# A change to a kernel

A Trainium2 kernel in raw Bass. Each change is traced through the code before it is run; then its result is given, and at the end why.

## The inputs

From the reference program:

~~~python
kernel_name = 'mk_adj_ffn_d2_adj_r2_2003b8'
~~~

The reference program's inputs, by name, type and shape:

~~~text
x: float32 [4096, 128]
adj: float32 [4096, 4096]
L0_gnn_gat_W: float32 [3, 128, 128]
L0_gnn_gat_a: float32 [3, 256, 1]
L0_gnn_edge_Wih: float32 [384, 128]
L0_gnn_edge_Whh: float32 [384, 128]
L0_gnn_edge_bih: float32 [384]
L0_gnn_edge_bhh: float32 [384]
L0_gnn_node_Wih: float32 [384, 128]
L0_gnn_node_Whh: float32 [384, 128]
L0_gnn_node_bih: float32 [384]
L0_gnn_node_bhh: float32 [384]
L0_ffn_Wr: float32 [128, 8]
L0_ffn_W1s: float32 [128, 512]
L0_ffn_b1s: float32 [512]
L0_ffn_W2s: float32 [512, 128]
L0_ffn_b2s: float32 [128]
L0_ffn_W1p: float32 [8, 128, 512]
L0_ffn_b1p: float32 [8, 512]
L0_ffn_W2p: float32 [8, 512, 128]
L0_ffn_b2p: float32 [8, 128]
L1_gnn_W1: float32 [128, 16]
L1_gnn_W2: float32 [16, 128, 128]
L1_gnn_b: float32 [16, 128]
L1_ffn_Wg: float32 [128, 8]
L1_ffn_bg: float32 [8]
L1_ffn_bias: float32 [8]
L1_ffn_W1: float32 [8, 128, 256]
L1_ffn_b1: float32 [8, 256]
L1_ffn_W2: float32 [8, 256, 128]
L1_ffn_b2: float32 [8, 128]
~~~

## The kernel

This version passes the check below. Parts that the changes do not touch are left out, as marked.

~~~python
import math
from contextlib import ExitStack
import concourse.bass as bass
from concourse import mybir
F32, BF16, FP16 = mybir.dt.float32, mybir.dt.bfloat16, mybir.dt.float16
I32, I16, F8 = mybir.dt.int32, mybir.dt.int16, mybir.dt.float8e4
BYTES = {F32: 4, BF16: 2, FP16: 2, I32: 4, I16: 2, F8: 1}
ALU = mybir.AluOpType
ACT = mybir.ActivationFunctionType
AX = mybir.AxisListType.X
ROP = bass.bass_isa.ReduceOp
ds = bass.ds
P = 128
N = 4096
NT = N // P
CH = 512
NC = N // CH
HEADS = 3
RB = 1024
NRB = N // RB
HB = 4
TS = 4
AS = 4
AU = 8
MS = 4
TPB = RB // P
LEVEL = 64
KL = 21
STEP = 55.5
SHIFT = 713.0 / 64.0
PART = KL * HEADS
POISON = float(2.0 ** 60)
CLEAN = float(2.0 ** 40)
# ... lines 34 to 36 left out
ROUND = float(1.5 * 2 ** 23)
TINY = 1e-30
EPS = 1e-5
SLOPE = 0.2
K1 = 16
NE = 8
FFN0 = (9, 4)
FFN1 = (8, 2)
C_ID, C_OFF, C_ONE, C_SD, C_SC, C_KK, C_PR, C_SG, C_AV, C_ST, C_END = (
    0, 128, 256, 384, 390, 396, 417, 425, 427, 555, 619)
SCRATCH = "Internal"
STOP = 99
def build(nc, a, out):
    with ExitStack() as ctx:
        base = (nc.sbuf_base + 63) // 64 * 64
        KB = 1024
        small = [base]
        R = base + 6 * KB
        def sb(name, shape, dt, kb=None):
            size = BYTES[dt] * math.prod(shape[1:])
            if kb is None:
                off = small[0]
                small[0] = (off + size + 63) // 64 * 64
                assert small[0] <= R
            else:
                off = R + int(kb * KB)
            return nc.alloc_sbuf_tensor_at(name, shape, dt, offset=off)
        def sem(name):
            return ctx.enter_context(nc.semaphore(name))
        def dram(name, shape, dt):
            return nc.dram_tensor(name, shape, dt, kind=SCRATCH).ap()
        class Chain:
            def __init__(self, eng, s, start=0):
                self.eng, self.s, self.start, self.n = eng, s, start, 0
            def link(self, ins):
                ins.then_inc(self.s, 1)
                self.n += 1
                self.eng.wait_ge(self.s, self.start + self.n)
# ... lines 75 to 90 left out
        xT = sb("xT", [P, N], F32, 0)
# ... lines 92 to 137 left out
        KR = sb("KR", [P, HEADS, N], I16, 100)
        RD = sb("RD", [P, HEADS, RB], F32, 124)
# ... lines 140 to 154 left out
        s1 = sb("s1", [P, NT, NE], F32, 59)
        s2 = sb("s2", [P, NT, NE], F32, 60)
        rs = sb("rs", [P, 8, NT], F32, 61)
        mk8 = sb("mk8", [NE, N], F32, 32)
        fWs = [sb(f"fWs{i}", [P, 18 * KB // 4], F32, 64 + 18 * i) for i in range(2)]
        fB1 = sb("fB1", [P, 36], F32, 100)
        fB2 = sb("fB2", [P, 9], F32, 100.5)
        hTp = [sb(f"hTp{i}", [P, N], BF16, 101 + 8 * i) for i in range(2)]
        hid = [sb(f"hid{i}", [P, CH], F32, 117 + 2 * i) for i in range(HB)]
        mB = sb("mB", [P, 2 * NE, CH], F32, 126)
        yT = [sb(f"yT{i}", [P, CH], F32, 158 + 2 * i) for i in range(2)]
        fW = [[sb(f"fW{i}{j}", [P, 18 * KB // 4], BF16, 162 + 18 * i + 9 * j) for j in range(2)]
              for i in range(2)]
        hidp = [sb(f"hidp{i}", [P, 2, CH], BF16, 64 + 2 * i) for i in range(12)]
        bw2f = sb("bw2f", [P, K1 * P], F32, 64)
        bw2 = [sb(f"bw2{i}", [P, K1 * P], BF16, 72 + 4 * i) for i in range(2)]
        bw1 = sb("bw1", [P, K1], F32, 80)
# ... lines 172 to 184 left out
        psum = ctx.enter_context(nc.psum_tensor("psum", [P, NC, CH], F32))
        flat = psum[:, :, :].rearrange("p b c -> p (b c)")
# ... lines 187 to 191 left out
        mk_d = [dram(f"mk_d{i}", [NE, N], F32) for i in range(2)]
        adj, adj_f = a["adjT"], a["adjT"].rearrange("a b -> (a b)")
        def S(*names):
            return [sem(n) for n in names]
        cst_in, x_in, gat_in, spilled = S("cst_in", "x_in", "gat_in", "spilled")
        dve_steps, dve_lv, dve_ffn0, dve_gru, dve_ffn1 = S("dve_steps", "dve_lv", "dve_ffn0", "dve_gru", "dve_ffn1")
# ... lines 198 to 220 left out
        gbr_ok, g_in, g_ps, g_gate, g_nin, g_tanh, g_new, g_scaled, g_used, dve_upd, seen = S(
            "gbr_ok", "g_in", "g_ps", "g_gate", "g_nin", "g_tanh", "g_new", "g_scaled", "g_used", "dve_upd", "seen")
        r_in, r_ps, r_sel, r_exp, r_tr, r_mk8, r_out = S(
            "r_in", "r_ps", "r_sel", "r_exp", "r_tr", "r_mk8", "r_out")
        up_done, act_done, down_done, y_used = [S(f"{n}_0", f"{n}_1") for n in
                                                ("up_done", "act_done", "down_done", "y_used")]
        hid_hi, hid_lo = [S(f"{n}_0", f"{n}_1") for n in ("hid_hi", "hid_lo")]
        hid_hd, = S("hid_hd")
        fw_hi, fh_hi, f_lo = S("fw_hi", "fh_hi", "f_lo")
        mB_in = [S("mB_in00", "mB_in01"), S("mB_in10", "mB_in11")]
        b_in, b_hi, b_split, b_w_lo, b_ps, b_node, b_node_ok, b_prod_a, b_prod_d, b_half, b_sum, b_x_hi, b_x = S(
            "b_in", "b_hi", "b_split", "b_w_lo", "b_ps", "b_node", "b_node_ok", "b_prod_a", "b_prod_d", "b_half", "b_sum",
            "b_x_hi", "b_x")
        l_in = S("l_in0", "l_in1", "l_in2", "l_in3")
        l_hi, l_lo, l_mm, l_add = S("l_hi", "l_lo", "l_mm", "l_add")
        out_done, = S("out_done")
        def nlast(q):
            return ds(q * CH, CH)
        block = ctx.enter_context(nc.Block())
        @block.sync
        def _(sp):
            sp.dma_start(cst[:, :], a["consts"]).then_inc(cst_in, 16)
            sp.dma_start(xT[:, :], a["xT"]).then_inc(x_in, 16)
            sp.dma_start(gwTt[:, :], a["gatWT"]).then_inc(gat_in, 16)
            sp.dma_start(ga[:, :, :], a["gatA"]).then_inc(gat_in, 16)
# ... lines 246 to 281 left out
            sp.dma_start(KR[:, :, :].rearrange("p i n -> p (i n)"),
                         kr_d.rearrange("i n -> (i n)").partition_broadcast(P)).then_inc(kr_out, 16)
            with sp.Fori(0, nsign) as sg:
                with sp.Fori(0, NT // TS) as i:
# ... lines 286 to 297 left out
            with sp.Fori(0, NRB) as rb:
# ... lines 299 to 309 left out
                for h in range(HEADS):
                    sp.dma_start(RD[:, h, :], rden_d[h:h + 1, ds(rb * RB, RB)]
                                 .rearrange("o n -> (o n)").partition_broadcast(P)).then_inc(rd_in, 16)
            sp.wait_ge(a_lo, NRB * nsign * NT + AS)
            sp.dma_start(xT[:, :], a["xT"]).then_inc(x_in, 16)
            sp.wait_ge(es_out, HEADS * NRB + 1)
            sp.dma_start(dB[:, :], diag_d.partition_broadcast(P)).then_inc(x_in, 16)
            def ffn_loads(k, nE, nF):
                if k == 1:
                    sp.wait_ge(l_mm, NT + 4)
                for name, tile in (("Wr", Wr[:, :]), ("rb", rb2[:, :, :]),
                                   ("W1", fWs[0][:, 0:nE * nF * P]), ("W2", fWs[1][:, 0:nE * nF * P]),
                                   ("B1", fB1[:, 0:nE * nF]), ("B2", fB2[:, 0:nE])):
                    src = a[f"{name}_{k}"]
                    if name == "rb":
                        src = src.rearrange("a e -> (a e)").partition_broadcast(P)
                        tile = rb2[:, :, :].rearrange("p a e -> p (a e)")
                    sp.dma_start(tile, src).then_inc(r_in, 16)
                sp.wait_ge(r_mk8, 4 * k + 1)
                sp.dma_start(mk_d[k][:, 0:2 * CH], mk8[:, 0:2 * CH]).then_inc(r_out, 16)
                sp.wait_ge(r_out, 32 * k + 16)
                def weights(s, q):
                    for e in range(NE):
                        sp.dma_start(mB[:, NE * s + e, :], mk_d[k][e, ds(q * CH, CH)].partition_broadcast(P)
                                     ).then_inc(mB_in[k][s], 16)
                weights(0, 0)
                sp.wait_ge(r_mk8, 4 * k + 4)
                sp.dma_start(mk_d[k][:, 2 * CH:], mk8[:, 2 * CH:]).then_inc(r_out, 16)
                sp.wait_ge(r_out, 32 * k + 32)
                sp.wait_ge(mB_in[k][0], 16 * NE)
                weights(1, 1)
                with sp.Fori(1, NC // 2) as i:
                    for s in range(2):
                        sp.wait_ge(y_used[k], (2 * i + s - 1) * nE + (3, 4)[k])
                        weights(s, 2 * i + s)
            ffn_loads(0, *FFN0)
            sp.wait_ge(dve_ffn0, NC * (2 * NE + 1))
            sp.dma_start(bw2f[:, :], a["b_W2"]).then_inc(b_in, 16)
            sp.dma_start(bw1[:, :], a["b_W1"]).then_inc(b_in, 16)
            sp.dma_start(bw1T[:, :], a["b_W1T"]).then_inc(b_in, 16)
# ... lines 350 to 357 left out
                    sp.wait_ge(l_lo, 4 * i + s - 3)
                    sp.dma_start(A4[s][:, :], adj[ds((4 * i + s) * P, P), :]).then_inc(l_in[s], 16)
            ffn_loads(1, *FFN1)
            sp.wait_ge(dve_ffn1, NC * 2 * NE)
            sp.dma_start(out, xT[:, :]).then_inc(out_done, 16)
            sp.wait_ge(out_done, 16)
            sp.wait_ge(spilled, 48)
        @block.gpsimd
        def _(pool):
# ... lines 367 to 376 left out
            def head_sums(rb):
                pool.wait_ge(es_out, HEADS * rb + HEADS + 1)
                for q in range(rb * RB // CH, (rb + 1) * RB // CH):
                    c = slice(q * CH, (q + 1) * CH)
                    pool.tensor_tensor(esT[:, c], esT[:, c], esP[:, 1, c], ALU.add).then_inc(es_add, 1)
                    pool.wait_ge(es_add, q + 1)
                    pool.tensor_tensor(esT[:, c], esT[:, c], esP[:, 2, c], ALU.add).then_inc(es_ok, 1)
# ... lines 384 to 403 left out
            with pool.Fori(0, NC) as q:
                for s in range(2):
                    n = 2 * q + s
                    pool.wait_ge(g_new, n + 3)
                    pool.sem_inc(seen, 1)
                    pool.tensor_tensor(gU[s][:, :], gU[s][:, :], dB[:, nlast(q)], ALU.mult).then_inc(g_scaled, 1)
                    pool.wait_ge(g_scaled, n + 1)
                    pool.wait_ge(g_used, n + 2)
                    pool.sem_inc(seen, 1)
                    pool.tensor_tensor(xT[:, nlast(q)], xT[:, nlast(q)], gU[s][:, :], ALU.add).then_inc(g_used, 1)
            def bilinear_weights():
                pool.wait_ge(b_hi, 1)
                pool.tensor_tensor(bw2[1][:, :], bw2f[:, :], bw2[0][:, :], ALU.subtract).then_inc(b_w_lo, 1)
                pool.wait_ge(b_hi, 2)
                pool.tensor_tensor(bw1b[1][:, :], bw1[:, :], bw1b[0][:, :], ALU.subtract).then_inc(b_w_lo, 1)
            bilinear_weights()
            def halve(n, s):
                pool.wait_ge(b_prod_a, n + 3)
                pool.wait_ge(b_prod_d, n + 3)
                pool.wait_ge(b_sum, n + 1)
                pool.tensor_tensor(halves[s][:, :, :], prod[s][:, 0:K1 // 2, :], prod[s][:, K1 // 2:, :],
                                   ALU.add).then_inc(b_half, 1)
            def split_x(n, s):
                hi = Xb[0][:, ds(n, 1), :].rearrange("p o f -> p (o f)")
                pool.wait_ge(b_x_hi, n + 1)
                pool.tensor_tensor(Xb[1][:, ds(n, 1), :].rearrange("p o f -> p (o f)"), xf[s][:, :], hi,
                                   ALU.subtract).then_inc(b_x, 1)
# ... lines 431 to 453 left out
        def lt_scalar(act, k, between=lambda: None):
            for q in range(NC):
                act.wait_ge(lt_centred, NC * k + q + 1)
                if q >= 4:
                    act.wait_ge(lt_sum, NC * k + q - 3)
                nc.scalar.activation(sqT[q % 4][:, :], hc[:, q * CH:(q + 1) * CH],
                                     ACT.Square).then_inc(lt_squared, 1)
            between()
            act.wait_ge(ln_var, 3 + k)
            nc.scalar.activation(stat[:, 3, :], stat[:, 2, :], ACT.Sqrt).then_inc(ln_std, 1)
        @block.scalar
        def _(act):
# ... lines 466 to 478 left out
            with act.Fori(0, groups) as g:
# ... lines 480 to 484 left out
                act.wait_ge(lv_all, g + 1)
                nc.scalar.activation(lsum[:, 0:N // 2], flat[:, 0:N // 2], ACT.Copy).then_inc(lv_copied, 1)
            act.wait_ge(frac_ok, 2)
            nc.scalar.activation(pow2[:, :], rem[:, :], ACT.Exp, scale=LEVEL * LN2).then_inc(wm_ok, 1)
# ... lines 489 to 522 left out
            def evacuate(rb):
                act.wait_ge(a_mm, (rb + 1) * nsign * NT + AS)
                nc.scalar.activation(nsT[:, rb * RB:(rb + 1) * RB], flat[:, HEADS * RB:], ACT.Copy).then_inc(ns_out, 1)
                nc.scalar.activation(esP[:, 2, rb * RB:(rb + 1) * RB], flat[:, 2 * RB:HEADS * RB],
                                     ACT.Copy).then_inc(ns_out, 1)
# ... lines 528 to 537 left out
            def gates(n, s):
                act.wait_ge(g_ps, n + 1)
                act.wait_ge(g_new, n + 1)
                nc.scalar.activation(gR[s][:, :], psum[:, 4 * s, :], ACT.Sigmoid,
                                     bias=gbr[:, s, 0:1]).then_inc(g_gate, 1)
                nc.scalar.activation(gZ[s][:, :], psum[:, 4 * s + 1, :], ACT.Sigmoid,
                                     bias=gbr[:, s, 1:2]).then_inc(g_gate, 1)
            def candidate(n, s):
                act.wait_ge(g_nin, n + 3)
                nc.scalar.activation(gM[s][:, :], gM[s][:, :], ACT.Tanh, bias=gruB[:, 2 * s, 2:3]).then_inc(g_tanh, 1)
# ... lines 548 to 554 left out
            candidate(2 * NC - 1, 1)
            def ffn_weights(k, nE, nF):
                act.wait_ge(r_in, 96 * (k + 1))
                for i in range(2):
                    nc.scalar.activation(fW[i][0][:, 0:nE * nF * P], fWs[i][:, 0:nE * nF * P],
                                         ACT.Copy).then_inc(fw_hi, 1)
            def ffn_scalar(k, nE, nF, func):
                for q in range(NC):
                    act.wait_ge(ln_done, 3 + NC * 2 * k + q)
                    nc.scalar.activation(hTp[0][:, q * CH:(q + 1) * CH], hT[:, q * CH:(q + 1) * CH],
                                         ACT.Copy).then_inc(fh_hi, 1)
                act.sem_inc(act_done[k], HB)
                ring = (12, 8)[k]
                def high(q, j):
                    act.wait_ge(act_done[k], q * (nE * nF) + HB + j + 1)
                    act.wait_ge(down_done[k], q * nE + j // nF + 1)
                    nc.scalar.activation(hidp[j % ring][:, 0, :], hid[j % HB][:, :],
                                         ACT.Copy).then_inc(hid_hi[k], 1)
                def hidden(q, j):
                    act.wait_ge(hid_lo[k], q * (nE * nF) + j + 1)
                    act.wait_ge(up_done[k], q * (nE * nF) + j + 1)
                    nc.scalar.activation(hid[j % HB][:, :], psum[:, j % HB, :], func,
                                         bias=fB1[:, j:j + 1]).then_inc(act_done[k], 1)
                    if j % 2:
                        high(q, j - 1)
                        if k == 1:
                            high(q, j)
                for j in range(HB):
                    hidden(0, j)
                act.wait_ge(r_sel, 3 * k + 2)
                nc.scalar.activation(rs[:, 3, :], rs[:, 2, :], ACT.Exp).then_inc(r_exp, 1)
                for b in range(4):
                    act.wait_ge(r_tr, 4 * k + b + 1)
                    half = N // 2 + b % 2 * (N // 4)
                    nc.scalar.activation(mk8[:, b * N // 4:(b + 1) * N // 4], flat[0:NE, half:half + N // 4],
                                         ACT.Copy).then_inc(r_mk8, 1)
                with act.Fori(0, NC - 1) as q:
                    for j in range(HB, nE * nF):
                        hidden(q, j)
                    for j in range(HB):
                        hidden(q + 1, j)
                for j in range(HB, nE * nF):
                    hidden(NC - 1, j)
            ffn_weights(0, *FFN0)
            lt_scalar(act, 0)
            ffn_scalar(0, *FFN0, ACT.Gelu)
            lt_scalar(act, 1)
            act.wait_ge(b_in, 64)
# ... lines 603 to 628 left out
        def ln_tensor(pe):
            for hf in range(2):
                for t in range(16 * hf, 16 * hf + 16):
                    last = nc.tensor.transpose(flat[:, t * P:(t + 1) * P], xT[:, t * P:(t + 1) * P], ident)
                last.then_inc(ln_turned, 1)
            for hf in range(2):
                pe.wait_ge(ln_normed, hf + 1)
                for t in range(16 * hf, 16 * hf + 16):
                    last = nc.tensor.transpose(flat[:, t * P:(t + 1) * P], hn[:, t, :], ident)
                last.then_inc(ln_back, 1)
        def lt_tensor(pe, k):
            for q in range(NC):
                if k == 0:
                    pe.wait_ge(g_nin, 2 * NC + (1 if q < 4 else 2))
                    pe.wait_ge(g_used, 2 * q + 4)
                if k == 2:
                    pe.wait_ge(l_add, q + 1)
                nc.tensor.matmul(psum[:, q, :], mean, xT[:, q * CH:(q + 1) * CH], start=True,
                                 stop=True).then_inc(lt_mean, 1)
            for q in range(NC):
                pe.wait_ge(lt_squared, NC * k + q + 1)
                for t in range(4):
                    last = nc.tensor.matmul(psum[:, 0, 4 * q + t:4 * q + t + 1], sqT[q % 4][:, t * P:(t + 1) * P],
                                            mean[:, 0:1], start=(q == 0 and t == 0), stop=True,
                                            skip_group_check=True)
                last.then_inc(lt_sum, 1)
            pe.wait_ge(ln_normed, 3 + k)
            for t in range(NT):
                last = nc.tensor.transpose(flat[:, t * P:(t + 1) * P], stat[:, 4, t:t + 1].to_broadcast([P, P]),
                                           ident)
                if t % 4 == 3:
                    last.then_inc(ln_back, 1)
        @block.tensor
        def _(pe):
# ... lines 663 to 681 left out
            def sums(mask, uv, done):
                for t in range(NT):
                    last = nc.tensor.matmul(psum[:, t // 16, 18 * (t % 16):18 * (t % 16) + 18],
                                            mask(t * P, P), uv,
                                            start=False, stop=False, skip_group_check=True)
                last.then_inc(done, 1)
# ... lines 688 to 703 left out
            def levels(mask, w, done):
                for q in range(NC):
                    last = nc.tensor.matmul(psum[:, q, :], w,
                                            mask(q * CH, CH), start=False, stop=False,
                                            skip_group_check=True)
                last.then_inc(done, 1)
# ... lines 710 to 776 left out
            with pe.Fori(0, NC) as q:
                for s in range(2):
# ... lines 779 to 783 left out
                    for g in range(2):
                        nc.tensor.matmul(psum[:, 4 * s + g, :], gruW[:, 2 * s, g * P:(g + 1) * P], src,
                                         start=True, stop=False)
                        nc.tensor.matmul(psum[:, 4 * s + g, :], gruW[:, 2 * s + 1, g * P:(g + 1) * P], hh,
                                         start=False, stop=True)
                    nc.tensor.matmul(psum[:, 4 * s + 2, :], gruW[:, 2 * s, 2 * P:], src, start=True, stop=True)
                    nc.tensor.matmul(psum[:, 4 * s + 3, :], gruW[:, 2 * s + 1, 2 * P:], hh, start=True,
                                     stop=True).then_inc(g_ps, 1)
            def ffn_tensor(k, nE, nF):
                ring, dn, lag = (12, 8)[k], (3, 4)[k], (1, 2)[k]
                pe.wait_ge(r_in, 96 * (k + 1))
                for t in range(NT):
                    if t % 4 == 0:
                        pe.wait_ge(ln_done, 3 + NC * 2 * k + t // 4)
                    last = nc.tensor.matmul(psum[:, 0, NE * t:NE * t + NE], hT[:, t * P:(t + 1) * P], Wr[:, :],
                                            start=(t == 0), stop=True, skip_group_check=True)
                last.then_inc(r_ps, 1)
                pe.sem_inc(down_done[k], ring // nF)
                pe.wait_ge(f_lo, (NC + 2) * (k + 1))
                parts = ((0, 0), (0, 1), (1, 0))
                def up(q, e):
                    for f in range(nF):
                        j = e * nF + f
                        pe.wait_ge(act_done[k], q * (nE * nF) + j + 1)
                        for w, (x, y) in enumerate(parts):
                            last = nc.tensor.matmul(psum[:, j % HB, :], fW[0][x][:, j * P:(j + 1) * P],
                                                    hTp[y][:, nlast(q)], start=(w == 0), stop=(w == 2))
                        last.then_inc(up_done[k], 1)
                def down(q, e):
                    pe.wait_ge(hid_lo[k], q * (nE * nF) + HB + (e + 1) * nF)
                    pe.wait_ge(y_used[k], q * nE + e + 1)
                    for f in range(nF):
                        j = e * nF + f
                        for w, (x, y) in enumerate(parts):
                            last = nc.tensor.matmul(psum[:, HB + e % dn, :], fW[1][x][:, j * P:(j + 1) * P],
                                                    hidp[j % ring][:, y, :], start=(f == 0 and w == 0),
                                                    stop=(f == nF - 1 and w == 2))
                    last.then_inc(down_done[k], 1)
                pe.wait_ge(r_sel, 3 * k + 1)
                for e in range(lag):
                    up(0, e)
                pe.wait_ge(r_sel, 3 * k + 3)
                for t in range(NT):
                    if t in (16, 24):
                        pe.wait_ge(r_mk8, 4 * k + t // 8 - 1)
                    last = nc.tensor.transpose(flat[0:NE, N // 2 + t % 16 * P:N // 2 + t % 16 * P + P],
                                               s1[:, t, :], ident)
                    if t % 8 == 7:
                        last.then_inc(r_tr, 1)
                pe.wait_ge(r_mk8, 4 * k + 4)
                with pe.Fori(0, NC - 1) as q:
                    for e in range(nE):
                        up(q + (e + lag) // nE, (e + lag) % nE)
                        down(q, e)
                for e in range(nE):
                    if e + lag < nE:
                        up(NC - 1, e + lag)
                    down(NC - 1, e)
            lt_tensor(pe, 0)
            ffn_tensor(0, *FFN0)
            pe.wait_ge(y_used[0], NC * FFN0[0] + 3)
            pe.wait_ge(dve_ffn0, NC * (2 * NE + 1))
            lt_tensor(pe, 1)
            pe.wait_ge(b_w_lo, 2)
            for t in range(NT):
# ... lines 849 to 892 left out
        def _(dve):
            V = nc.vector
            c = Chain(dve, dve_steps)
            def inverse_root(t):
                c.link(V.reciprocal(stat[:, 4, t], stat[:, 3, t]))
                c.link(V.tensor_tensor(stat[:, 5, t], stat[:, 4, t], stat[:, 4, t], ALU.mult))
                c.link(V.tensor_tensor(stat[:, 5, t], stat[:, 5, t], stat[:, 2, t], ALU.mult))
                c.link(V.tensor_scalar(stat[:, 5, t], stat[:, 5, t], -0.5, 1.5, ALU.mult, ALU.add))
                return V.tensor_tensor(stat[:, 4, t], stat[:, 4, t], stat[:, 5, t], ALU.mult)
            def ln_vector():
# ... lines 903 to 911 left out
                for hf in range(2):
# ... lines 913 to 920 left out
                    V.tensor_tensor(hn[:, t, :], hn[:, t, :], stat[:, 4, t].unsqueeze(2).to_broadcast([P, 16, P]),
                                    ALU.mult).then_inc(ln_normed, 1)
            def low_weights(k, nE, nF):
                for i in range(2):
                    dve.wait_ge(fw_hi, 2 * k + i + 1)
                    V.tensor_tensor(fW[i][1][:, 0:nE * nF * P], fWs[i][:, 0:nE * nF * P],
                                    fW[i][0][:, 0:nE * nF * P], ALU.subtract).then_inc(f_lo, 1)
            def lt_vector(k, between=lambda: None):
                for q in range(NC):
                    xq = slice(q * CH, (q + 1) * CH)
                    dve.wait_ge(lt_mean, NC * k + q + 1)
                    V.tensor_tensor(hc[:, xq], xT[:, xq], psum[:, q, :], ALU.subtract).then_inc(lt_centred, 1)
                between()
                dve.wait_ge(lt_sum, NC * (k + 1))
                V.tensor_scalar(stat[:, 2, :], psum[:, 0, 0:NT], EPS, None, ALU.add).then_inc(ln_var, 1)
                dve.wait_ge(ln_std, 3 + k)
                inverse_root(slice(0, NT)).then_inc(ln_normed, 1)
                for q in range(NC):
                    xq = slice(q * CH, (q + 1) * CH)
                    dve.wait_ge(ln_back, 3 + NC * k + q)
                    V.tensor_tensor(hT[:, xq], hc[:, xq], psum[:, q, :], ALU.mult).then_inc(ln_done, 1)
            dve.wait_ge(cst_in, 16)
            c.link(V.memset(zero[:, :], 0.0))
# ... lines 944 to 960 left out
            for n in range(NT):
# ... lines 962 to 966 left out
                V.tensor_scalar(keep[:, n * N:(n + 1) * N], Ar[s][:, :], 0.0, None, ALU.is_gt,
                                saturate=False).then_inc(m_mask, 1)
            dve.wait_ge(m_neg, NT)
            V.tensor_reduce(sm[:, 9:10], negs[:, :], AX, ALU.add).then_inc(neg_rows, 1)
# ... lines 971 to 1028 left out
            LVSTEPS = 8
            dve.sem_inc(ly_mask, 1)
            dve.sem_inc(lv_ind, 1)
            def level_weights(l, sg, cap, exp, nexp, last):
# ... lines 1033 to 1041 left out
                W = lvW[:, :, :].rearrange("p (t h) k -> p t (h k)", h=HEADS)
                U = lvU[:, :, :].rearrange("p (t h) k -> p t (h k)", h=HEADS)
                PZ = lvP[:, :, :].rearrange("p (t h) k -> p t (h k)", h=HEADS)
# ... lines 1045 to 1047 left out
            with dve.Fori(0, groups) as g:
# ... lines 1049 to 1067 left out
                dve.wait_ge(lv_sel, g + 1)
                V.tensor_tensor(acc6[:, :], acc6[:, :], flat[0:6, :], ALU.add).then_inc(lv_ind, 1)
                dve.wait_ge(lv_ind, 3 * g + 4)
                assert l.n == LVSTEPS, l.n
# ... lines 1072 to 1081 left out
                def scaled(t, s):
                    dve.wait_ge(t_ps, sg * NT + t + 1)
                    dve.wait_ge(t_lo, sg * NT + t + 1)
                    V.scalar_tensor_tensor(
                        out=tf[s][:, 0:HEADS, :], in0=psum[:, s, 0:HEADS * P].rearrange("p (h f) -> p h f", f=P),
                        scalar=sgn[:, ds(sg, 1)],
                        in1=wm[:, ds((sg * NT + t) * HEADS, HEADS)].unsqueeze(2).to_broadcast([P, HEADS, P]),
                        op0=ALU.mult, op1=ALU.mult).then_inc(t_mul, 1)
                def low(t, s):
                    dve.wait_ge(t_hi, sg * NT + t + 1)
                    V.tensor_tensor(tb[s][:, :, 1, :], tf[s][:, :, :], tb[s][:, :, 0, :],
                                    ALU.subtract).then_inc(t_lo, 1)
# ... lines 1094 to 1110 left out
            def weighted_parts(rb, m, s):
                n = rb * nsign * NT + AU * m + s
                dve.wait_ge(a_hi, n + 1)
                dve.wait_ge(a_mm, n + 1)
                V.tensor_tensor(Alo[s % AS][:, :], Ab[s % AS][:, :], Ahi[s % AS][:, :], ALU.subtract).then_inc(a_lo, 1)
                dve.wait_ge(a_s, n + 1)
                dve.wait_ge(a_mm, n + 3)
                V.tensor_tensor(ph[s % 2][:, :, :], ss[s % 2][:, :, :],
                                Ahi[s % AS][:, :].unsqueeze(1).to_broadcast([P, HEADS, RB]), ALU.mult).then_inc(a_ph, 1)
                dve.wait_ge(a_lo, n + AS + 1)
                V.tensor_tensor(pl[s % 2][:, :, :], ss[s % 2][:, :, :],
                                Alo[s % AS][:, :].unsqueeze(1).to_broadcast([P, HEADS, RB]), ALU.mult).then_inc(a_pl, 1)
            def evacuate(rb):
                dve.wait_ge(a_mm, (rb + 1) * nsign * NT + AS)
                dve.wait_ge(rd_in, rb * 48 + 48)
                c_rb = slice(rb * RB, (rb + 1) * RB)
                for h in range(2):
                    V.tensor_tensor(esP[:, h, c_rb], flat[:, h * RB:(h + 1) * RB], RD[:, h, :],
                                    ALU.mult).then_inc(es_out, 1)
                dve.wait_ge(ns_out, 2 * rb + 2)
                V.tensor_tensor(esP[:, 2, c_rb], esP[:, 2, c_rb], RD[:, 2, :], ALU.mult).then_inc(es_out, 1)
# ... lines 1132 to 1146 left out
            def reset(q, s, n):
                gc = Chain(dve, dve_gru, n)
                dve.wait_ge(g_new, n + 1)
                dve.wait_ge(g_gate, n * 2 + 2)
                gc.link(V.scalar_tensor_tensor(out=gM[s][:, :], in0=psum[:, 4 * s + 3, :],
                                               scalar=gruB[:, 2 * s + 1, 2:3], in1=gR[s][:, :], op0=ALU.add,
                                               op1=ALU.mult))
                V.tensor_tensor(gM[s][:, :], gM[s][:, :], psum[:, 4 * s + 2, :], ALU.add).then_inc(g_nin, 1)
            def update(q, s, n):
                gc = Chain(dve, dve_upd, 2 * n)
                dve.wait_ge(g_tanh, n + 1)
                dve.wait_ge(g_used, n + 1)
                gc.link(V.tensor_tensor(gU[s][:, :], hT[:, nlast(q)], gM[s][:, :], ALU.subtract))
                gc.link(V.tensor_tensor(gU[s][:, :], gU[s][:, :], gZ[s][:, :], ALU.mult))
                V.tensor_tensor(gU[s][:, :], gU[s][:, :], gM[s][:, :], ALU.add).then_inc(g_new, 1)
# ... lines 1162 to 1168 left out
            update(NC - 1, 1, 2 * NC - 1)
            def ffn_vector(k, nE, nF):
                fsem, per = (dve_ffn0, dve_ffn1)[k], 2 * NE + (nE - NE)
                dn = (3, 4)[k]
                credits, hold, ring, lag = dn, (3, 4)[k], (12, 8)[k], (1, 2)[k]
                T = [P, NT, NE]
                dve.sem_inc(y_used[k], credits)
                dve.sem_inc(hid_lo[k], HB)
                for q in range(NC):
                    c_q = slice(q * CH, (q + 1) * CH)
                    dve.wait_ge(fh_hi, NC * k + q + 1)
                    V.tensor_tensor(hTp[1][:, c_q], hT[:, c_q], hTp[0][:, c_q], ALU.subtract).then_inc(f_lo, 1)
                dve.wait_ge(r_ps, k + 1)
                ps = psum[:, 0, 0:NT * NE].rearrange("p (t e) -> p t e", e=NE)
# ... lines 1183 to 1203 left out
                V.tensor_tensor(s1[:, :, :], s1[:, :, :], s2[:, :, :], ALU.add).then_inc(r_sel, 1)
                def high(q, e):
                    def hi(j):
                        dve.wait_ge(act_done[k], q * (nE * nF) + HB + j + 1)
                        dve.wait_ge(down_done[k], q * nE + e + 1)
                        V.tensor_copy(hidp[j % ring][:, 0, :], hid[j % HB][:, :]).then_inc(hid_hd, 1)
                    def lo(j):
                        if k == 1:
                            dve.wait_ge(hid_hi[k], q * (nE * nF) + j + 1)
                        elif j % 2:
                            dve.wait_ge(hid_hd, q * (nE * nF // 2) + j // 2 + 1)
                        else:
                            dve.wait_ge(hid_hi[k], q * (nE * nF // 2) + j // 2 + 1)
                        V.tensor_tensor(hidp[j % ring][:, 1, :], hid[j % HB][:, :], hidp[j % ring][:, 0, :],
                                        ALU.subtract).then_inc(hid_lo[k], 1)
                    for j in range(e * nF, (e + 1) * nF, 2):
                        if k == 0:
                            hi(j + 1)
                        lo(j)
                        lo(j + 1)
                def weighted(q, i, half, e, f):
                    xq = xT[:, nlast(q)]
                    if e == nE - NE:
                        dve.wait_ge(mB_in[k][half], (i + 1) * (16 * NE))
                    dve.wait_ge(down_done[k], q * nE + hold + e + 1)
                    y = psum[:, HB + e % dn, :]
                    if e < nE - NE:
                        f.link(V.scalar_tensor_tensor(out=xq, in0=y, scalar=fB2[:, e:e + 1], in1=xq,
                                                      op0=ALU.add, op1=ALU.add))
                    else:
                        f.link(V.scalar_tensor_tensor(out=yT[e % 2][:, :], in0=y, scalar=fB2[:, e:e + 1],
                                                      in1=mB[:, half * NE + e - (nE - NE), :], op0=ALU.add,
                                                      op1=ALU.mult))
                        f.link(V.tensor_tensor(xq, xq, yT[e % 2][:, :], ALU.add))
                    dve.sem_inc(y_used[k], 1)
                def chunk(q, i, half, more):
                    f = Chain(dve, fsem, q * per)
                    for e in range(nE):
                        if e + lag < nE or more:
                            high(q + (e + lag) // nE, (e + lag) % nE)
                        weighted(q, i, half, e, f)
                    assert f.n == per
                for e in range(lag):
                    high(0, e)
                with dve.Fori(0, NC // 2 - 1) as i:
                    for half in range(2):
                        chunk(2 * i + half, i, half, True)
                chunk(NC - 2, NC // 2 - 1, 0, True)
                chunk(NC - 1, NC // 2 - 1, 1, False)
            lt_vector(0, lambda: low_weights(0, *FFN0))
            ffn_vector(0, *FFN0)
            lt_vector(1)
            for q in range(NC):
# ... lines 1257 to 1264 left out
            def products(n, s):
                dve.wait_ge(b_ps, n + 1)
                dve.wait_ge(b_half, n + 1)
                V.tensor_tensor(prod[s][:, K1 // 2:, :],
                                psum[:, 4 * s + 2:4 * s + 4, :].rearrange("p b (k f) -> p (b k) f", f=P),
                                nodek[:, ds(n, 1), K1 // 2:].rearrange("p o k -> p (o k)").unsqueeze(2)
                                .to_broadcast([P, K1 // 2, P]), ALU.mult).then_inc(b_prod_d, 1)
            def summed(n, s):
                dve.wait_ge(b_half, n + 3)
                dve.wait_ge(b_x, n + 1)
                V.tensor_reduce(xf[s][:, :], halves[s][:, :, :].rearrange("p k f -> p f k"), AX,
                                ALU.add).then_inc(b_sum, 1)
                dve.wait_ge(b_sum, n + 3)
                V.tensor_copy(Xb[0][:, ds(n, 1), :].rearrange("p o f -> p (o f)"), xf[s][:, :]).then_inc(b_x_hi, 1)
# ... lines 1279 to 1301 left out
def kernel(**inputs):
# ... lines 1303 to 1307 left out
    def tiles_last(b, n):
        return b.reshape(n, P).T
    def expert_w1(w):
        return w.transpose(1, 0, 2).reshape(P, -1)
    def expert_w2(w):
        e, f, d = w.shape
        return w.reshape(e, f // P, P, d).transpose(2, 0, 1, 3).reshape(P, -1)
# ... lines 1315 to 1358 left out
    for name, v in arrays.items():
        v = np.ascontiguousarray(v)
        sent["in_" + name] = v
        aps[name] = nc.dram_tensor("in_" + name, v.shape, mb.dt.from_np(v.dtype), kind="ExternalInput").ap()
    out = nc.dram_tensor("out_xT", (P, N), F32, kind="ExternalOutput").ap()
# ... lines 1364 to 1367 left out
~~~

## The check

Each version is built for the chip and then run in the instruction-level simulator with its race detector on. The run must end, and the outputs must be finite and agree with the reference within bounds. A version can fail by a data race, a semaphore race, a deadlock, NaN or inf, wrong values, a read of memory that it has not written, or a refusal by the build. The simulator fills memory that was never written with NaN and refuses most reads of bytes that still belong to an earlier tile.

## Change 1, to the kernel above

~~~diff
--- before.py
+++ after.py
@@ -19,6 +19,8 @@
 RB = 1024
 NRB = N // RB
 HB = 4
+CW = 1024
+NW = N // CW
 TS = 4
 AS = 4
 AU = 8
@@ -160,12 +162,12 @@
         fB1 = sb("fB1", [P, 36], F32, 100)
         fB2 = sb("fB2", [P, 9], F32, 100.5)
         hTp = [sb(f"hTp{i}", [P, N], BF16, 101 + 8 * i) for i in range(2)]
-        hid = [sb(f"hid{i}", [P, CH], F32, 117 + 2 * i) for i in range(HB)]
-        mB = sb("mB", [P, 2 * NE, CH], F32, 126)
-        yT = [sb(f"yT{i}", [P, CH], F32, 158 + 2 * i) for i in range(2)]
+        hid = [sb(f"hid{i}", [P, CW], F32, 117 + 4 * i) for i in range(HB)]
+        mB = [sb(f"mB{i}", [P, CW], F32, kb) for i, kb in enumerate((133, 137, 141, 145, 149, 153, 157, 96))]
+        yT = [sb(f"yT{i}", [P, CW], F32, 48 + 4 * i) for i in range(2)]
         fW = [[sb(f"fW{i}{j}", [P, 18 * KB // 4], BF16, 162 + 18 * i + 9 * j) for j in range(2)]
               for i in range(2)]
-        hidp = [sb(f"hidp{i}", [P, 2, CH], BF16, 64 + 2 * i) for i in range(12)]
+        hidp = [sb(f"hidp{i}", [P, 2, CW], BF16, 64 + 4 * i) for i in range(8)]
         bw2f = sb("bw2f", [P, K1 * P], F32, 64)
         bw2 = [sb(f"bw2{i}", [P, K1 * P], BF16, 72 + 4 * i) for i in range(2)]
         bw1 = sb("bw1", [P, K1], F32, 80)
@@ -227,7 +229,7 @@
         hid_hi, hid_lo = [S(f"{n}_0", f"{n}_1") for n in ("hid_hi", "hid_lo")]
         hid_hd, = S("hid_hd")
         fw_hi, fh_hi, f_lo = S("fw_hi", "fh_hi", "f_lo")
-        mB_in = [S("mB_in00", "mB_in01"), S("mB_in10", "mB_in11")]
+        mB_in = S("mB_in0", "mB_in1", "mB_in2", "mB_in3")
         b_in, b_hi, b_split, b_w_lo, b_ps, b_node, b_node_ok, b_prod_a, b_prod_d, b_half, b_sum, b_x_hi, b_x = S(
             "b_in", "b_hi", "b_split", "b_w_lo", "b_ps", "b_node", "b_node_ok", "b_prod_a", "b_prod_d", "b_half", "b_sum",
             "b_x_hi", "b_x")
@@ -236,6 +238,8 @@
         out_done, = S("out_done")
         def nlast(q):
             return ds(q * CH, CH)
+        def wide(q):
+            return ds(q * CW, CW)
         block = ctx.enter_context(nc.Block())
         @block.sync
         def _(sp):
@@ -326,24 +330,21 @@
                         tile = rb2[:, :, :].rearrange("p a e -> p (a e)")
                     sp.dma_start(tile, src).then_inc(r_in, 16)
                 sp.wait_ge(r_mk8, 4 * k + 1)
-                sp.dma_start(mk_d[k][:, 0:2 * CH], mk8[:, 0:2 * CH]).then_inc(r_out, 16)
+                sp.dma_start(mk_d[k][:, 0:CW], mk8[:, 0:CW]).then_inc(r_out, 16)
                 sp.wait_ge(r_out, 32 * k + 16)
-                def weights(s, q):
+                def weights(q, e):
+                    sp.dma_start(mB[e][:, :], mk_d[k][e, ds(q * CW, CW)].partition_broadcast(P)).then_inc(mB_in[e // 2], 16)
+                for e in range(NE):
+                    weights(0, e)
+                sp.wait_ge(r_mk8, 4 * k + 4)
+                sp.dma_start(mk_d[k][:, CW:], mk8[:, CW:]).then_inc(r_out, 16)
+                sp.wait_ge(r_out, 32 * k + 32)
+                with sp.Fori(1, NW) as q:
                     for e in range(NE):
-                        sp.dma_start(mB[:, NE * s + e, :], mk_d[k][e, ds(q * CH, CH)].partition_broadcast(P)
-                                     ).then_inc(mB_in[k][s], 16)
-                weights(0, 0)
-                sp.wait_ge(r_mk8, 4 * k + 4)
-                sp.dma_start(mk_d[k][:, 2 * CH:], mk8[:, 2 * CH:]).then_inc(r_out, 16)
-                sp.wait_ge(r_out, 32 * k + 32)
-                sp.wait_ge(mB_in[k][0], 16 * NE)
-                weights(1, 1)
-                with sp.Fori(1, NC // 2) as i:
-                    for s in range(2):
-                        sp.wait_ge(y_used[k], (2 * i + s - 1) * nE + (3, 4)[k])
-                        weights(s, 2 * i + s)
+                        sp.wait_ge(y_used[k], (q - 1) * nE + (nE - NE) + e + 1 + 2)
+                        weights(q, e)
             ffn_loads(0, *FFN0)
-            sp.wait_ge(dve_ffn0, NC * (2 * NE + 1))
+            sp.wait_ge(dve_ffn0, NW * (2 * NE + 1))
             sp.dma_start(bw2f[:, :], a["b_W2"]).then_inc(b_in, 16)
             sp.dma_start(bw1[:, :], a["b_W1"]).then_inc(b_in, 16)
             sp.dma_start(bw1T[:, :], a["b_W1T"]).then_inc(b_in, 16)
@@ -358,7 +359,7 @@
                     sp.wait_ge(l_lo, 4 * i + s - 3)
                     sp.dma_start(A4[s][:, :], adj[ds((4 * i + s) * P, P), :]).then_inc(l_in[s], 16)
             ffn_loads(1, *FFN1)
-            sp.wait_ge(dve_ffn1, NC * 2 * NE)
+            sp.wait_ge(dve_ffn1, NW * 2 * NE)
             sp.dma_start(out, xT[:, :]).then_inc(out_done, 16)
             sp.wait_ge(out_done, 16)
             sp.wait_ge(spilled, 48)
@@ -563,17 +564,17 @@
                     act.wait_ge(ln_done, 3 + NC * 2 * k + q)
                     nc.scalar.activation(hTp[0][:, q * CH:(q + 1) * CH], hT[:, q * CH:(q + 1) * CH],
                                          ACT.Copy).then_inc(fh_hi, 1)
-                act.sem_inc(act_done[k], HB)
-                ring = (12, 8)[k]
+                act.sem_inc(act_done[k], 2)
+                ring = 8
                 def high(q, j):
-                    act.wait_ge(act_done[k], q * (nE * nF) + HB + j + 1)
+                    act.wait_ge(act_done[k], q * (nE * nF) + 2 + j + 1)
                     act.wait_ge(down_done[k], q * nE + j // nF + 1)
                     nc.scalar.activation(hidp[j % ring][:, 0, :], hid[j % HB][:, :],
                                          ACT.Copy).then_inc(hid_hi[k], 1)
                 def hidden(q, j):
                     act.wait_ge(hid_lo[k], q * (nE * nF) + j + 1)
                     act.wait_ge(up_done[k], q * (nE * nF) + j + 1)
-                    nc.scalar.activation(hid[j % HB][:, :], psum[:, j % HB, :], func,
+                    nc.scalar.activation(hid[j % HB][:, :], flat[:, j % 2 * CW:j % 2 * CW + CW], func,
                                          bias=fB1[:, j:j + 1]).then_inc(act_done[k], 1)
                     if j % 2:
                         high(q, j - 1)
@@ -588,13 +589,13 @@
                     half = N // 2 + b % 2 * (N // 4)
                     nc.scalar.activation(mk8[:, b * N // 4:(b + 1) * N // 4], flat[0:NE, half:half + N // 4],
                                          ACT.Copy).then_inc(r_mk8, 1)
-                with act.Fori(0, NC - 1) as q:
+                with act.Fori(0, NW - 1) as q:
                     for j in range(HB, nE * nF):
                         hidden(q, j)
                     for j in range(HB):
                         hidden(q + 1, j)
                 for j in range(HB, nE * nF):
-                    hidden(NC - 1, j)
+                    hidden(NW - 1, j)
             ffn_weights(0, *FFN0)
             lt_scalar(act, 0)
             ffn_scalar(0, *FFN0, ACT.Gelu)
@@ -790,7 +791,7 @@
                     nc.tensor.matmul(psum[:, 4 * s + 3, :], gruW[:, 2 * s + 1, 2 * P:], hh, start=True,
                                      stop=True).then_inc(g_ps, 1)
             def ffn_tensor(k, nE, nF):
-                ring, dn, lag = (12, 8)[k], (3, 4)[k], (1, 2)[k]
+                ring, lag = 8, (1, 2)[k]
                 pe.wait_ge(r_in, 96 * (k + 1))
                 for t in range(NT):
                     if t % 4 == 0:
@@ -806,18 +807,22 @@
                         j = e * nF + f
                         pe.wait_ge(act_done[k], q * (nE * nF) + j + 1)
                         for w, (x, y) in enumerate(parts):
-                            last = nc.tensor.matmul(psum[:, j % HB, :], fW[0][x][:, j * P:(j + 1) * P],
-                                                    hTp[y][:, nlast(q)], start=(w == 0), stop=(w == 2))
+                            for b in range(2):
+                                last = nc.tensor.matmul(psum[:, j % 2 * 2 + b, :], fW[0][x][:, j * P:(j + 1) * P],
+                                                        hTp[y][:, ds(q * CW + b * CH, CH)], start=(w == 0),
+                                                        stop=(w == 2))
                         last.then_inc(up_done[k], 1)
                 def down(q, e):
-                    pe.wait_ge(hid_lo[k], q * (nE * nF) + HB + (e + 1) * nF)
-                    pe.wait_ge(y_used[k], q * nE + e + 1)
+                    pe.wait_ge(y_used[k], q * nE + e + (2 if nE % 2 and e == 0 else 1))
                     for f in range(nF):
                         j = e * nF + f
+                        pe.wait_ge(hid_lo[k], q * (nE * nF) + HB + j + 1)
                         for w, (x, y) in enumerate(parts):
-                            last = nc.tensor.matmul(psum[:, HB + e % dn, :], fW[1][x][:, j * P:(j + 1) * P],
-                                                    hidp[j % ring][:, y, :], start=(f == 0 and w == 0),
-                                                    stop=(f == nF - 1 and w == 2))
+                            for b in range(2):
+                                last = nc.tensor.matmul(psum[:, 4 + e % 2 * 2 + b, :],
+                                                        fW[1][x][:, j * P:(j + 1) * P],
+                                                        hidp[j % ring][:, y, b * CH:b * CH + CH],
+                                                        start=(f == 0 and w == 0), stop=(f == nF - 1 and w == 2))
                     last.then_inc(down_done[k], 1)
                 pe.wait_ge(r_sel, 3 * k + 1)
                 for e in range(lag):
@@ -831,18 +836,18 @@
                     if t % 8 == 7:
                         last.then_inc(r_tr, 1)
                 pe.wait_ge(r_mk8, 4 * k + 4)
-                with pe.Fori(0, NC - 1) as q:
+                with pe.Fori(0, NW - 1) as q:
                     for e in range(nE):
                         up(q + (e + lag) // nE, (e + lag) % nE)
                         down(q, e)
                 for e in range(nE):
                     if e + lag < nE:
-                        up(NC - 1, e + lag)
-                    down(NC - 1, e)
+                        up(NW - 1, e + lag)
+                    down(NW - 1, e)
             lt_tensor(pe, 0)
             ffn_tensor(0, *FFN0)
-            pe.wait_ge(y_used[0], NC * FFN0[0] + 3)
-            pe.wait_ge(dve_ffn0, NC * (2 * NE + 1))
+            pe.wait_ge(y_used[0], NW * FFN0[0] + 2)
+            pe.wait_ge(dve_ffn0, NW * (2 * NE + 1))
             lt_tensor(pe, 1)
             pe.wait_ge(b_w_lo, 2)
             for t in range(NT):
@@ -1169,8 +1174,7 @@
             update(NC - 1, 1, 2 * NC - 1)
             def ffn_vector(k, nE, nF):
                 fsem, per = (dve_ffn0, dve_ffn1)[k], 2 * NE + (nE - NE)
-                dn = (3, 4)[k]
-                credits, hold, ring, lag = dn, (3, 4)[k], (12, 8)[k], (1, 2)[k]
+                credits, hold, ring, lag = 2, (2, 4)[k], 8, (1, 2)[k]
                 T = [P, NT, NE]
                 dve.sem_inc(y_used[k], credits)
                 dve.sem_inc(hid_lo[k], HB)
@@ -1204,7 +1208,7 @@
                 V.tensor_tensor(s1[:, :, :], s1[:, :, :], s2[:, :, :], ALU.add).then_inc(r_sel, 1)
                 def high(q, e):
                     def hi(j):
-                        dve.wait_ge(act_done[k], q * (nE * nF) + HB + j + 1)
+                        dve.wait_ge(act_done[k], q * (nE * nF) + 2 + j + 1)
                         dve.wait_ge(down_done[k], q * nE + e + 1)
                         V.tensor_copy(hidp[j % ring][:, 0, :], hid[j % HB][:, :]).then_inc(hid_hd, 1)
                     def lo(j):
@@ -1221,35 +1225,32 @@
                             hi(j + 1)
                         lo(j)
                         lo(j + 1)
-                def weighted(q, i, half, e, f):
-                    xq = xT[:, nlast(q)]
-                    if e == nE - NE:
-                        dve.wait_ge(mB_in[k][half], (i + 1) * (16 * NE))
+                def weighted(q, e, f):
+                    xq, p = xT[:, wide(q)], e - (nE - NE)
+                    if p >= 0 and p % 2 == 0:
+                        dve.wait_ge(mB_in[p // 2], (k * NW + q + 1) * 32)
                     dve.wait_ge(down_done[k], q * nE + hold + e + 1)
-                    y = psum[:, HB + e % dn, :]
-                    if e < nE - NE:
+                    y = flat[:, (2 + e % 2) * CW:(3 + e % 2) * CW]
+                    if p < 0:
                         f.link(V.scalar_tensor_tensor(out=xq, in0=y, scalar=fB2[:, e:e + 1], in1=xq,
                                                       op0=ALU.add, op1=ALU.add))
                     else:
                         f.link(V.scalar_tensor_tensor(out=yT[e % 2][:, :], in0=y, scalar=fB2[:, e:e + 1],
-                                                      in1=mB[:, half * NE + e - (nE - NE), :], op0=ALU.add,
-                                                      op1=ALU.mult))
+                                                      in1=mB[p][:, :], op0=ALU.add, op1=ALU.mult))
                         f.link(V.tensor_tensor(xq, xq, yT[e % 2][:, :], ALU.add))
                     dve.sem_inc(y_used[k], 1)
-                def chunk(q, i, half, more):
+                def chunk(q, more):
                     f = Chain(dve, fsem, q * per)
                     for e in range(nE):
                         if e + lag < nE or more:
                             high(q + (e + lag) // nE, (e + lag) % nE)
-                        weighted(q, i, half, e, f)
+                        weighted(q, e, f)
                     assert f.n == per
                 for e in range(lag):
                     high(0, e)
-                with dve.Fori(0, NC // 2 - 1) as i:
-                    for half in range(2):
-                        chunk(2 * i + half, i, half, True)
-                chunk(NC - 2, NC // 2 - 1, 0, True)
-                chunk(NC - 1, NC // 2 - 1, 1, False)
+                with dve.Fori(0, NW - 1) as q:
+                    chunk(q, True)
+                chunk(NW - 1, False)
             lt_vector(0, lambda: low_weights(0, *FFN0))
             ffn_vector(0, *FFN0)
             lt_vector(1)
~~~

### Trace

1. Hunks in order.
- `CW = 1024`, `NW = 4`.
- Buffers: `hid` [P,1024] F32 at kb 117–133; `mB` becomes eight tiles of 4 KiB at 133–161 and 96–100; `yT` at 48–56; `hidp` eight tiles at 64–96.
- `mB_in`: four semaphores, shared by k=0 and k=1.
- `wide(q)` helper.
- SP `ffn_loads`: one DMA per expert, new `y_used` wait, `sp.wait_ge(mB_in[k][0], ...)` removed; `dve_ffn0/1` totals use NW.
- ACT: `act_done` credit 2, ring 8, reads `flat[:, j % 2 * CW ...]` (banks 0–1 or 2–3), loops to NW.
- PE: `up` writes banks `j % 2 * 2 + b`; `down` writes `4 + e % 2 * 2 + b`; new `y_used` and per-f `hid_lo` waits; final waits.
- DVE: credits 2, hold (2,4), ring 8; `weighted` reads banks 4–5 or 6–7 and `mB[p]`; chunk loop.

2. Layout. `hid[3]` ends at 133, `mB[6]` at 161, `fW` starts at 162; `hidp[7]` ends at 96, `mB[7]` at 100, where `fB1` starts. `yT` at 48–56 lies above `mk8` (32–48) and below `s1` (59). The definitions of `hT`, `hc`, `Wr`, `rb2`, `stat` and the middle of ffn_vector are left out, so overlap with 48–56 cannot be tested. The top of SBUF is unchanged.

3. Does `mB[7]` clobber `fWs[1]` (82–100)? For k=0 the used part is 36·128·4 = 18432 bytes, all of it. Readers are ACT `ffn_weights` and DVE `low_weights`. The write waits `r_mk8 >= 1`, which follows `r_tr`, which follows PE's `pe.wait_ge(f_lo, (NC + 2) * (k + 1))`. `f_lo` = 10 includes both `low_weights` subtractions, each of which waited `fw_hi`. Both readers are thus complete. For k=1 the reload covers 82–90 only, and follows `l_mm`, long after `dve_ffn0` = 68.

4. Does `mB[0..6]` at 133–161 meet new neighbours? The old `mB` and `yT` covered 126–162 after the same `r_mk8` wait. `hid` now reaches into 125–133; its first write waits `up_done`, behind `f_lo` and `r_sel`. Nothing printed is live there then.

5. Up banks, k=0 (36 per chunk, even). `up` j waits `act_done >= 36q + j + 1`; with credit 2 this means hidden(j−2) is complete, the last reader of the same bank pair. q=1, j=0: 37 = 2 + 35, so hidden(0,34), parity 0. Router bank 0 is closed by `r_sel >= 3k + 1`. For k=1, 16 per chunk, same parity rule holds. The two banks b are separate groups, each with its own `start`; each matmul writes 512 fp32. The Trainium skill, "TensorE: Matmul & The Clock Gate", states matmuls complete in program order, so `last.then_inc` covers all six.

6. Prologue deadlock? PE issues four up units (lag·nF = 4), j=2 needing `act_done >= 3`, i.e. hidden(0,0). ACT runs hidden(0,0..3) before `r_sel >= 3k + 2`; they need `hid_lo >= j + 1` (credit 4), `up_done`, and in `high` `down_done >= 1` or 2 against credit `ring // nF` = 2 (k=0), 4 (k=1). None depends on DVE beyond `r_sel >= 3k + 1` and credits set at its start. The prologue completes.

7. `hid` ring of 4. hidden(j) waits `hid_lo >= base + j + 1`, lo(j−4) done; lo follows its `hi` through `hid_hi` or `hid_hd`. Both `high` waits use 2 + j + 1, meaning hidden(j) is complete. Consistent with the credit.

8. `hidp` ring 8, k=0: 36 % 8 = 4, and slots use the local j. Expert e uses slots 0–3 when even, 4–7 when odd. `high` for (q,e) waits `down_done >= 9q + e + 1`; with credit 2 that is 9q + e − 1 downs complete, the unit two back. Within a chunk that is the previous user of the slots. At the boundary: (0,8) has j = 32..35, slots 0–3; (1,0) has j = 0..3, slots 0–3 again. In the old code 36 % 12 = 0 avoided this. ACT `high(1,0)` waits `down_done >= 10`, i.e. 8 downs, (0,0)..(0,7). down(0,8), which reads `hidp[0..3]`, is the ninth and raises the count to 11.

9. Can the write arrive before down(0,8) reads? PE order at e=8: `up(1,0)` then `down(0,8)`. ACT: hidden(1,0) waits `hid_lo >= 37` (lo(0,32) done) and `up_done >= 37`; hidden(1,1) needs 38; then `high(1,0)` writes `hidp[0][:, 0, :]`, waiting `act_done >= 39` and `down_done >= 10`. down(0,7) was issued before `up(1,0)`, so 10 is already met. PE meanwhile is held in `up(1,0)` at j=2 on `act_done >= 39` and j=3 on `act_done >= 40`, so `high(1,0)` runs beside those matmuls, while down(0,8) still lies ahead. No wait links the ACT write to the PE read of `hidp[0][:, 0, :]`. DVE: chunk(0) at e=8 calls `high(1,0)` before `weighted(0,8)`; `hi(1)` waits `down_done >= 10` as well and writes `hidp[1]`, lo writes the low halves. These too are unordered against down(0,8). This is a write-after-read race on SBUF. For k=1, 16 % 8 = 0 and credit 4 points four experts back, the same slots, so that case is closed.

10. Is the same boundary handled for the down banks? (0,8) and (1,0) both use banks 4–5. `y_used >= 9q + e + 2` for e=0 with odd nE: q=1 gives 11 = 2 + 9, weighted(0,8) done; q=0 gives 2, the credit. e=1, q=1: 11, beyond the needed (0,7). The bank reuse is closed; only `hidp` lacks the matching extra count. First use of banks 4–7 follows `r_mk8 >= 4k + 4`.

11. `weighted` waits `down_done >= q·nE + hold + e + 1`, hold equal to the PE credit (2, 4): own down complete. `down` f waits `hid_lo >= base + 4 + j + 1`: lo(j) complete. Reading two PSUM banks in one instruction is allowed on trn2 per the Trainium skill, "Advanced Engine Details and Errata"; one PSUM input only.

12. `mB` loads. Each `mB_in[i]` takes two DMAs per chunk, waited at 32·(4k + q + 1), full counts only. Reload of `mB[e]` for q waits `y_used >= 9(q−1) + 1 + e + 3`; q=1, e=0: 4, weighted(0,1) done, the reader of p=0. That follows DVE's wait on 32, so increments do not mix. k=1 loads follow `dve_ffn0` = 68. Chunk 0 uses `mk8[:, 0:1024]`, block b=0; later chunks follow `r_out >= 32k + 32`.

13. Totals: per = 17, 4·17 = 68; k=1 4·16 = 64; `y_used[0]` ends at 36 + 2 = 38. All match. No cycle appears in steady state: each wait points to an earlier unit.

14. Weighing. The `hidp[0..3]` reuse between down(0,8) and high(1,0) has no ordering on any schedule and is met at the first chunk boundary of FFN0, with the race detector on. Wrong values would follow only later. An overlap of `yT` with unprinted tiles remains possible but would also be a race or stale read. The forecast is a data race.

Verdict before the run: it fails with a data race (chance of passing: 3 in 100).

### Result

The version failed with a data race.

~~~text
RaceCondition: Single-core race (core 0)
READ(hidp0_182) without proper synchronization with prior op WRITE(hidp0_182) which is Activation instruction #757, but this READ is only synchronized with Activation instructions through #756.
Prior Instruction I-4402 : ACT Activation wait:S[down_done_0]>=R[Activation_tmp_4399] out=[dt.bfloat16@hidp0_182_set:[[2048, 128], [1, 1024]]] in=[dt.float32@hid0_164_set:[[1024, 128], [1, 1024]], 0, 1, 0] func=ActivationFunctionType.Copy  update:S[hid_hi_0]++1
Current Instruction I-9801 :  PE Matmult wait:S[hid_lo_0]>=R[PE_tmp_9798] out=[dt.float32@psum_set+2048:[[4096, 128], [1, 512]]] in=[dt.bfloat16@hidp0_182_set:[[2048, 128], [1, 512]], dt.bfloat16@fW10_180_set+4096:[[4608, 128], [1, 128]]] start_tensor_calc=True stop_tensor_calc=False tile_size=(128, 128) tile_position=(0, 0) 
~~~

## Trying a fix

Steps 8 and 9 found this. The PE matmult reads hidp0 with fW10+4096, so j=32, down(0,8), into bank 4 (psum+2048). ACT #757 is high(1,0) writing that slot. Both writers need one more down for expert 0 when nE is odd.

~~~diff
--- before.py
+++ after.py
@@ -569,5 +569,5 @@
                 def high(q, j):
                     act.wait_ge(act_done[k], q * (nE * nF) + 2 + j + 1)
-                    act.wait_ge(down_done[k], q * nE + j // nF + 1)
+                    act.wait_ge(down_done[k], q * nE + j // nF + (2 if nE % 2 and j < nF else 1))
                     nc.scalar.activation(hidp[j % ring][:, 0, :], hid[j % HB][:, :],
                                          ACT.Copy).then_inc(hid_hi[k], 1)
@@ -1210,5 +1210,5 @@
                     def hi(j):
                         dve.wait_ge(act_done[k], q * (nE * nF) + 2 + j + 1)
-                        dve.wait_ge(down_done[k], q * nE + e + 1)
+                        dve.wait_ge(down_done[k], q * nE + e + (2 if nE % 2 and e == 0 else 1))
                         V.tensor_copy(hidp[j % ring][:, 0, :], hid[j % HB][:, :]).then_inc(hid_hd, 1)
                     def lo(j):
~~~

At q=1 both writers now wait for 11, credit 2 plus nine downs, so down(0,8) has read its slots. At q=0 the count 2 is the credit. The risk is a cycle: up(1,0) needs only hidden(1,0) and hidden(1,1), both ahead of the first blocked high, and down(0,8) needs weighted(0,6), already past. FFN1 is unchanged. What remains is a second fault among left-out tiles, such as one under yT. Chance of passing: 88 in 100.

The patched version passed the check.

The run confirms that the two changed waits remove the reported race and bring in no deadlock; the patched version was not run on a chip. It does not test either wait alone. The patch cures the fault: each writer now waits for the slots' last reader. It gives up the overlap of expert 0's `hidp` writes in the next chunk with `down(q, 8)`. The `hidp` waits of FFN1 need no such change, since there 16 % 8 = 0 and the credit of 4 points four experts back, to the same slots.

## Why change 1 failed

The rule comes from the code: a slot's writer must count the `down` that last read the slot. Slots use the chunk-local `j % ring`, so a fixed distance in experts names that reader across a chunk boundary only where the units per chunk divide by the ring.

The `down_done` wait also stands in the original kernel. There ring 12 (36 % 12 = 0) and credit 3 protected it: a count of 10 meant seven downs, through expert 6, whose j = 24..27 were the last users of slots 0–3.

A chip would be harmed too (not run): the Trainium skill, "Trainium Architecture — The Big Picture", states that engines are ordered only by semaphores, so expert 8 can read the next chunk's values.

The trace in hindsight. Steps 8 and 9 decided it, and they hold: 36 % 8 = 4, a wait of 10 against the 11 that `down(0, 8)` produces.

The second set of writes named in step 9, DVE's `hi` and `lo` into slots 0–3, is ordered in the patched version as well: `hi(1)` of chunk 1 waits for 11, and the `lo` writes follow it on the same engine.

Steps 2 and 4 (neighbours of `yT` and `hid`), step 3 (`l_mm`) and step 5 (the `r_sel` release of bank 0) rested partly on left-out lines. The patched version keeps `yT` at 48–56 and `hid` at 117–133, which settles the doubt about their neighbours for the simulator only.

To carry over. When a change resizes a buffer ring indexed by a chunk-local counter (`j % ring`), check whether the units per chunk divide by the ring size. Where they do not, the ring can still be used, as in the patch, but the distance to the last reader changes at the boundary and the wait has to cover that reader there too. Run the last unit of one chunk and the first of the next by hand, to see that the writer's wait counts the slot's true last reader.
